# A change to a kernel

A Trainium2 kernel in Tile. Each change is traced through the code before it is run; then its result is given, and at the end why.

## The inputs

The reference program's inputs, by name, type and shape:

~~~text
L0_attn_x: float32 [2, 4096, 256]
L0_attn_time_mix_k: float32 [256]
L0_attn_time_mix_v: float32 [256]
L0_attn_time_mix_r: float32 [256]
L0_attn_W_k: float32 [256, 256]
L0_attn_W_v: float32 [256, 256]
L0_attn_W_r: float32 [256, 256]
L0_attn_W_o: float32 [256, 256]
L0_attn_time_decay: float32 [256]
L0_attn_time_first: float32 [256]
L0_ffn_w1_w: float32 [1024, 256]
L0_ffn_w1_s: float32 [1024]
L0_ffn_w2_w: float32 [1024, 256]
L0_ffn_w2_s: float32 [1024]
L0_ffn_h1_w: float32 [1024, 1024]
L0_ffn_h1_s: float32 [1024]
L0_ffn_h2_w: float32 [1024, 1024]
L0_ffn_h2_s: float32 [1024]
L0_ffn_w3_w: float32 [256, 1024]
L0_ffn_w3_s: float32 [256]
~~~

## The kernel

This version passes the check below.

~~~python
from contextlib import ExitStack
import concourse.bass as bass
import concourse.tile as tile
from concourse import mybir
from concourse._compat import with_exitstack
F32 = mybir.dt.float32
F32R = mybir.dt.float32r
AF = mybir.ActivationFunctionType
ALU = mybir.AluOpType
P = 128
B, T, D, HID = 2, 4096, 256, 1024
TS = 512
ND = D // P
NH = HID // P
NT = T // TS
PIECE = 512
LN_EPS = 1e-5
NEG_CLAMP = -30.0
WKV_EPS = 1e-9
LOG_ZERO = -3.0e38
MK, MV, MR, DECAY, FIRST, S3 = (ND * n for n in range(6))
S1, S2, SH1, SH2 = (6 * ND + NH * n for n in range(4))
NVEC = 6 * ND + 4 * NH
@with_exitstack
def tile_rwkv_block(
    ctx: ExitStack,
    tc: tile.TileContext,
    x: bass.AP,
    vecs: bass.AP,
    w_attn: bass.AP,
    w1: bass.AP,
    w2: bass.AP,
    h1: bass.AP,
    h2: bass.AP,
    w3: bass.AP,
    out: bass.AP,
):
    nc = tc.nc
    flags = ctx.enter_context(tc.tile_pool(name="flags", bufs=1))
    with ExitStack() as inner:
        inexact = split_block(inner, tc, flags, x, vecs, w_attn, w1, w2, h1, h2, w3, out)
    count = nc.values_load(inexact, min_val=0, max_val=1)
    with tc.If(count > 0):
        with ExitStack() as inner:
            general_block(inner, tc, x, vecs, w_attn, w1, w2, h1, h2, w3, out)
def split_block(ctx, tc, flags, x, vecs, w_attn, w1, w2, h1, h2, w3, out):
    nc = tc.nc
    tensor, vector, scalar = nc.tensor, nc.vector, nc.scalar
    const = ctx.enter_context(tc.tile_pool(name="const", bufs=1))
    xpool = ctx.enter_context(tc.tile_pool(name="x", bufs=3))
    wide = ctx.enter_context(tc.tile_pool(name="wide", bufs=4))
    one = ctx.enter_context(tc.tile_pool(name="one", bufs=1))
    tmp = ctx.enter_context(tc.tile_pool(name="tmp", bufs=3))
    hid = ctx.enter_context(tc.tile_pool(name="hid", bufs=16))
    stream = ctx.enter_context(tc.tile_pool(name="stream", bufs=3))
    dram = ctx.enter_context(tc.tile_pool(name="dram", bufs=1, space=bass.MemoryType.DRAM))
    ps_attn = ctx.enter_context(tc.tile_pool(name="ps_attn", bufs=3, space=bass.MemoryType.PSUM))
    ps_ffn = ctx.enter_context(tc.tile_pool(name="ps_ffn", bufs=5, space=bass.MemoryType.PSUM))
    tiles = [(b, n) for b in range(B) for n in range(NT)]
    def hbm(t, b, n):
        return t[b, :, n * TS : (n + 1) * TS].rearrange("(h p) t -> p h t", p=P)
    def load_x(i):
        x_sb = xpool.tile([P, ND, TS], F32, tag="x", name="x_sb")
        nc.sync.dma_start(out=x_sb, in_=hbm(x, *tiles[i]))
        return x_sb
    loaded = {0: load_x(0)}
    vec = const.tile([P, NVEC], F32, name="vec")
    nc.sync.dma_start(out=vec, in_=vecs)
    wa_sb = const.tile([P, 4, ND, D], F32, name="wa_sb")
    nc.sync.dma_start(out=wa_sb, in_=w_attn)
    w1_sb = const.tile([P, ND, HID], F32R, name="w1_sb")
    w2_sb = const.tile([P, ND, HID], F32R, name="w2_sb")
    h1_sb = const.tile([P, NH, HID], F32R, name="h1_sb")
    w3_sb = const.tile([P, NH, D], F32R, name="w3_sb")
    h2_hbm = dram.tile([NH, P, NH, P], F32R, name="h2_hbm")
    for sb, src in ((w1_sb, w1), (w2_sb, w2), (h1_sb, h1)):
        nc.gpsimd.dma_start(out=sb, in_=src)
    for f in range(NH):
        nc.gpsimd.dma_start(out=h2_hbm[f], in_=h2[:, :, f * P : (f + 1) * P])
    nc.gpsimd.dma_start(out=w3_sb, in_=w3)
    mean_w = const.tile([P, P], F32, name="mean_w")
    vector.memset(mean_w, 1.0 / D)
    mean_wr = const.tile([P, P], F32R, name="mean_wr")
    scalar.activation(mean_wr, mean_w, AF.Copy)
    eps = const.tile([P, 1], F32, name="eps")
    vector.memset(eps, LN_EPS)
    unmix = const.tile([P, 3 * ND], F32, name="unmix")
    vector.tensor_scalar(unmix, vec[:, 0 : 3 * ND], -1.0, 1.0, ALU.mult, ALU.add)
    prev = const.tile([P, ND, 1], F32, name="prev")
    log_max = const.tile([P, ND], F32, name="log_max")
    numer = const.tile([P, ND], F32, name="numer")
    pieces = []
    for sb, src in ((w1_sb, w1), (w2_sb, w2), (h1_sb, h1), (w3_sb, w3)):
        n = src.shape[1] * src.shape[2] // PIECE
        sb, src = (t.rearrange("p a b -> p (a b)") for t in (sb, src))
        pieces += [(sb[:, k * PIECE : (k + 1) * PIECE], src[:, k * PIECE : (k + 1) * PIECE]) for k in range(n)]
    rounded = const.tile([P, len(pieces) + NH * (NH * P // PIECE)], F32, name="rounded")
    found = iter(range(rounded.shape[1]))
    def compare(kept, given, shape):
        raw = tmp.tile(shape, F32, tag="full", name="raw")
        nc.sync.dma_start(out=raw, in_=given)
        j = next(found)
        vector.scalar_tensor_tensor(
            raw, raw, 1.0, kept.bitcast(F32), ALU.mult, ALU.not_equal, accum_out=rounded[:, j : j + 1]
        )
    def col(base, j):
        return vec[:, base + j : base + j + 1]
    def product(psum, weights, src):
        n = len(src)
        for c in range(n):
            tensor.matmul(psum, weights(c), src[c], start=c == 0, stop=c == n - 1)
    def split_product(psum, weights, src):
        n = len(src)
        for c in range(n):
            hi, lo = src[c]
            tensor.matmul(psum, weights(c), hi, start=c == 0, stop=False)
            tensor.matmul(psum, weights(c), lo, start=False, stop=c == n - 1)
    def split(hi, lo, full):
        scalar.activation(hi, full, AF.Copy)
        vector.tensor_tensor(lo, full, hi.bitcast(F32), ALU.subtract)
    def average(psum, both, busy):
        if busy:
            parts = one.tile([P, 2, TS], F32R, tag="sc", name="parts")
            split(parts[:, 0, :], parts[:, 1, :], both)
            split_product(psum, lambda c: mean_wr, [(parts[:, 0, :], parts[:, 1, :])])
        else:
            tensor.matmul(psum, mean_w, both, start=True, stop=True)
    def layernorm(src, xc, busy):
        both = one.tile([P, TS], F32, tag="both", name="both")
        vector.tensor_tensor(both, src[:, 0, :], src[:, 1, :], ALU.add)
        mean = ps_attn.tile([P, TS], F32, tag="pa", name="mean")
        average(mean, both, busy)
        for h in range(ND):
            vector.tensor_tensor(xc[:, h, :], src[:, h, :], mean, ALU.subtract)
        yield
        sq = wide.tile([P, ND, TS], F32, tag="wide", name="sq")
        scalar.activation(sq, xc, AF.Square)
        vector.tensor_tensor(sq[:, 0, :], sq[:, 0, :], sq[:, 1, :], ALU.add)
        var = ps_attn.tile([P, TS], F32, tag="pa", name="var")
        average(var, sq[:, 0, :], busy)
        rstd = one.tile([P, TS], F32, tag="both", name="rstd")
        scalar.activation(rstd, var, AF.Sqrt, bias=eps)
        yield
        vector.reciprocal(rstd, rstd)
        for h in range(ND):
            vector.tensor_tensor(xc[:, h, :], xc[:, h, :], rstd, ALU.mult)
        yield
    def wkv(h, k, v, r, y, first):
        w, u = col(DECAY, h), col(FIRST, h)
        lm = one.tile([P, TS + 1], F32, tag="lm", name="lm")
        num = one.tile([P, TS + 1], F32, tag="num", name="num")
        if first:
            vector.memset(lm[:, 0:1], LOG_ZERO)
            vector.memset(num[:, 0:1], 0.0)
        else:
            vector.tensor_copy(lm[:, 0:1], log_max[:, h : h + 1])
            vector.tensor_copy(num[:, 0:1], numer[:, h : h + 1])
        vector.tensor_tensor_scan(
            lm[:, 1:], w.to_broadcast([P, TS]), k, lm[:, 0:1], ALU.add, ALU.max
        )
        vector.tensor_copy(log_max[:, h : h + 1], lm[:, TS:])
        old = lm[:, :TS]
        sc = one.tile([P, 2, TS], F32, tag="sc", name="sc")
        vector.scalar_tensor_tensor(sc[:, 1, :], old, w, k, ALU.add, ALU.subtract)
        vector.tensor_scalar(sc[:, 0, :], sc[:, 1, :], NEG_CLAMP, 0.0, ALU.max, ALU.min)
        vector.tensor_scalar(sc[:, 1, :], sc[:, 1, :], 0.0, -NEG_CLAMP, ALU.max, ALU.min)
        scalar.activation(sc[:, 0, :], sc[:, 0, :], AF.Exp)
        scalar.activation(sc[:, 1, :], sc[:, 1, :], AF.Exp, scale=-1.0)
        so = one.tile([P, 2, TS], F32, tag="so", name="so")
        vector.scalar_tensor_tensor(so[:, 1, :], k, u, old, ALU.add, ALU.subtract)
        vector.tensor_scalar(so[:, 1, :], so[:, 1, :], NEG_CLAMP, -NEG_CLAMP, ALU.max, ALU.min)
        scalar.activation(so[:, 0, :], so[:, 1, :], AF.Sigmoid, scale=-1.0)
        scalar.activation(so[:, 1, :], so[:, 1, :], AF.Sigmoid)
        yield
        vector.tensor_tensor(sc[:, 1, :], sc[:, 1, :], v, ALU.mult)
        vector.tensor_tensor_scan(
            num[:, 1:], sc[:, 0, :], sc[:, 1, :], num[:, 0:1], ALU.mult, ALU.add
        )
        vector.tensor_copy(numer[:, h : h + 1], num[:, TS:])
        yield
        vector.tensor_tensor(so[:, 0, :], so[:, 0, :], num[:, :TS], ALU.mult)
        vector.tensor_tensor(so[:, 1, :], so[:, 1, :], v, ALU.mult)
        yield
        vector.tensor_tensor(so[:, 0, :], so[:, 0, :], so[:, 1, :], ALU.add)
        vector.tensor_tensor(y[:, h, :], so[:, 0, :], r, ALU.mult)
        yield
    def attention(i, got):
        first = tiles[i][1] == 0
        x_sb = loaded.pop(i)
        if i + 1 < len(tiles):
            loaded[i + 1] = load_x(i + 1)
        xn = one.tile([P, ND, TS + 1], F32, tag="xn", name="xn")
        if first:
            vector.memset(xn[:, :, 0:1], 0.0)
        else:
            vector.tensor_copy(xn[:, :, 0:1], prev)
        yield from layernorm(x_sb, xn[:, :, 1:], i > 0)
        vector.tensor_copy(prev, xn[:, :, TS:])
        mixed = []
        for m in range(3):
            mx = wide.tile([P, ND, TS], F32, tag="wide", name="mx")
            for h in range(ND):
                j = m * ND + h
                vector.tensor_scalar(mx[:, h, :], xn[:, h, :TS], unmix[:, j : j + 1], None, ALU.mult)
                vector.scalar_tensor_tensor(
                    mx[:, h, :], xn[:, h, 1:], vec[:, j : j + 1], mx[:, h, :], ALU.mult, ALU.add
                )
            mixed.append([mx[:, h, :] for h in range(ND)])
            yield
        yield
        y = wide.tile([P, ND, TS], F32, tag="wide", name="y")
        for h in range(ND):
            kvr = []
            for m, name in enumerate("kvr"):
                ps = ps_attn.tile([P, TS], F32, tag="pa", name="ps_" + name)
                product(ps, lambda c, m=m: wa_sb[:, m, c, h * P : (h + 1) * P], mixed[m])
                sb = one.tile([P, TS], F32, tag=name, name=name)
                scalar.activation(sb, ps, AF.Sigmoid if name == "r" else AF.Copy)
                kvr.append(sb)
            yield
            yield from wkv(h, *kvr, y, first)
        for h in range(ND):
            ps = ps_attn.tile([P, TS], F32, tag="pa", name="ps_o")
            product(
                ps,
                lambda c: wa_sb[:, 3, c, h * P : (h + 1) * P],
                [y[:, c, :] for c in range(ND)],
            )
            vector.tensor_tensor(x_sb[:, h, :], x_sb[:, h, :], ps, ALU.add)
        yield
        x2 = wide.tile([P, ND, TS], F32, tag="wide", name="x2")
        yield from layernorm(x_sb, x2, i > 0)
        x2_hi = one.tile([P, ND, TS], F32R, tag="x2_hi", name="x2_hi")
        x2_lo = one.tile([P, ND, TS], F32R, tag="x2_lo", name="x2_lo")
        split(x2_hi, x2_lo, x2)
        got[i] = (x_sb, [(x2_hi[:, c, :], x2_lo[:, c, :]) for c in range(ND)])
    def hidden():
        return (
            hid.tile([P, TS], F32R, tag="hi", name="hi"),
            hid.tile([P, TS], F32R, tag="lo", name="lo"),
        )
    def ffn(i, x1, x2):
        if i > 0:
            for kept, given in pieces[2 * (i - 1) : 2 * i]:
                compare(kept, given, [P, PIECE])
        ha = []
        for f in range(NH):
            fs = slice(f * P, (f + 1) * P)
            pa = ps_ffn.tile([P, TS], F32, tag="pf", name="pa")
            split_product(pa, lambda c: w1_sb[:, c, fs], x2)
            pb = ps_ffn.tile([P, TS], F32, tag="pf", name="pb")
            split_product(pb, lambda c: w2_sb[:, c, fs], x2)
            full = tmp.tile([P, TS], F32, tag="full", name="gated")
            scalar.activation(full, pa, AF.Silu, scale=col(S1, f))
            vector.scalar_tensor_tensor(full, pb, col(S2, f), full, ALU.mult, ALU.mult)
            hi, lo = hidden()
            split(hi, lo, full)
            ha.append((hi, lo))
            yield
        for layer, scales in enumerate((SH1, SH2)):
            src, ha = ha, []
            for f in range(NH):
                fs = slice(f * P, (f + 1) * P)
                if layer == 1:
                    block = stream.tile([P, NH, P], F32R, tag="h2", name="h2_sb")
                    nc.sync.dma_start(out=block.bitcast(F32), in_=h2_hbm[f].bitcast(F32))
                ps = ps_ffn.tile([P, TS], F32, tag="pf", name="ph")
                split_product(ps, lambda c: block[:, c, :] if layer else h1_sb[:, c, fs], src)
                hi, lo = hidden()
                scalar.activation(hi, ps, AF.Gelu, scale=col(scales, f))
                full = tmp.tile([P, TS], F32, tag="full", name="full")
                scalar.activation(full, ps, AF.Gelu, scale=col(scales, f))
                vector.tensor_tensor(lo, full, hi.bitcast(F32), ALU.subtract)
                ha.append((hi, lo))
                if layer == 1 and i == f + 1:
                    n = PIECE // P
                    for c in range(0, NH, n):
                        compare(block[:, c : c + n, :], h2[:, c : c + n, fs], [P, n, P])
                yield
        for h in range(ND):
            ps = ps_ffn.tile([P, TS], F32, tag="pf", name="po")
            split_product(ps, lambda c: w3_sb[:, c, h * P : (h + 1) * P], ha)
            vector.scalar_tensor_tensor(
                x1[:, h, :], ps, col(S3, h), x1[:, h, :], ALU.mult, ALU.add
            )
            yield
        nc.sync.dma_start(out=hbm(out, *tiles[i]), in_=x1)
    got = {}
    for _ in attention(0, got):
        pass
    for i in range(len(tiles)):
        ahead = attention(i + 1, got) if i + 1 < len(tiles) else iter(())
        for _ in ffn(i, *got.pop(i)):
            next(ahead, None)
        for _ in ahead:
            pass
        if i == NH:
            assert len(pieces) <= 2 * (len(tiles) - 1)
    total = flags.tile([P, 1], F32, name="total")
    vector.tensor_reduce(total, rounded, mybir.AxisListType.X, ALU.add)
    everywhere = ps_attn.tile([P, 1], F32, tag="pa", name="everywhere")
    tensor.matmul(everywhere, mean_w, total, start=True, stop=True)
    inexact = flags.tile([P, 1], mybir.dt.int32, name="inexact")
    vector.tensor_scalar(inexact, everywhere, 0.0, None, ALU.is_gt)
    return inexact[0:1, 0:1]
def general_block(
    ctx: ExitStack,
    tc: tile.TileContext,
    x: bass.AP,
    vecs: bass.AP,
    w_attn: bass.AP,
    w1: bass.AP,
    w2: bass.AP,
    h1: bass.AP,
    h2: bass.AP,
    w3: bass.AP,
    out: bass.AP,
):
    nc = tc.nc
    tensor, vector, scalar = nc.tensor, nc.vector, nc.scalar
    const = ctx.enter_context(tc.tile_pool(name="const", bufs=1))
    xpool = ctx.enter_context(tc.tile_pool(name="x", bufs=2))
    wide = ctx.enter_context(tc.tile_pool(name="wide", bufs=4))
    one = ctx.enter_context(tc.tile_pool(name="one", bufs=1))
    two = ctx.enter_context(tc.tile_pool(name="two", bufs=2))
    hid = ctx.enter_context(tc.tile_pool(name="hid", bufs=2))
    ps_attn = ctx.enter_context(tc.tile_pool(name="ps_attn", bufs=3, space=bass.MemoryType.PSUM))
    ps_ffn = ctx.enter_context(tc.tile_pool(name="ps_ffn", bufs=5, space=bass.MemoryType.PSUM))
    tiles = [(b, n) for b in range(B) for n in range(NT)]
    def hbm(t, b, n):
        return t[b, :, n * TS : (n + 1) * TS].rearrange("(h p) t -> p h t", p=P)
    def load_x(i):
        x_sb = xpool.tile([P, ND, TS], F32, tag="x", name="x_sb")
        nc.sync.dma_start(out=x_sb, in_=hbm(x, *tiles[i]))
        return x_sb
    loaded = {0: load_x(0)}
    vec = const.tile([P, NVEC], F32, name="vec")
    nc.sync.dma_start(out=vec, in_=vecs)
    wa_sb = const.tile([P, 4, ND, D], F32, name="wa_sb")
    nc.sync.dma_start(out=wa_sb, in_=w_attn)
    w1_sb = const.tile([P, ND, HID], F32, name="w1_sb")
    w2_sb = const.tile([P, ND, HID], F32, name="w2_sb")
    h1_sb = const.tile([P, NH, HID], F32, name="h1_sb")
    h2_sb = const.tile([P, NH, HID], F32, name="h2_sb")
    w3_sb = const.tile([P, NH, D], F32, name="w3_sb")
    for sb, src in ((w1_sb, w1), (w2_sb, w2), (h1_sb, h1), (h2_sb, h2), (w3_sb, w3)):
        nc.sync.dma_start(out=sb, in_=src)
    mean_w = const.tile([P, P], F32, name="mean_w")
    vector.memset(mean_w, 1.0 / D)
    eps = const.tile([P, 1], F32, name="eps")
    vector.memset(eps, LN_EPS)
    unmix = const.tile([P, 3 * ND], F32, name="unmix")
    vector.tensor_scalar(unmix, vec[:, 0 : 3 * ND], -1.0, 1.0, ALU.mult, ALU.add)
    prev = const.tile([P, ND, 1], F32, name="prev")
    log_max = const.tile([P, ND], F32, name="log_max")
    numer = const.tile([P, ND], F32, name="numer")
    def col(base, j):
        return vec[:, base + j : base + j + 1]
    def product(psum, weights, src):
        n = len(src)
        for c in range(n):
            tensor.matmul(psum, weights(c), src[c], start=c == 0, stop=c == n - 1)
    def layernorm(src, dst, xc):
        mean = ps_attn.tile([P, TS], F32, tag="pa", name="mean")
        product(mean, lambda c: mean_w, [src[:, h, :] for h in range(ND)])
        for h in range(ND):
            vector.tensor_tensor(xc[:, h, :], src[:, h, :], mean, ALU.subtract)
        yield
        sq = wide.tile([P, ND, TS], F32, tag="wide", name="sq")
        scalar.activation(sq, xc, AF.Square)
        var = ps_attn.tile([P, TS], F32, tag="pa", name="var")
        product(var, lambda c: mean_w, [sq[:, h, :] for h in range(ND)])
        rstd = one.tile([P, TS], F32, tag="rstd", name="rstd")
        scalar.activation(rstd, var, AF.Sqrt, bias=eps)
        yield
        vector.reciprocal(rstd, rstd)
        for h in range(ND):
            vector.tensor_tensor(dst[:, h, :], xc[:, h, :], rstd, ALU.mult)
        yield
    def wkv(h, k, v, r, y, first):
        w, u = col(DECAY, h), col(FIRST, h)
        lm = one.tile([P, TS + 1], F32, tag="lm", name="lm")
        num = one.tile([P, TS + 1], F32, tag="num", name="num")
        if first:
            vector.memset(lm[:, 0:1], LOG_ZERO)
            vector.memset(num[:, 0:1], 0.0)
        else:
            vector.tensor_copy(lm[:, 0:1], log_max[:, h : h + 1])
            vector.tensor_copy(num[:, 0:1], numer[:, h : h + 1])
        vector.tensor_tensor_scan(
            lm[:, 1:], w.to_broadcast([P, TS]), k, lm[:, 0:1], ALU.add, ALU.max
        )
        vector.tensor_copy(log_max[:, h : h + 1], lm[:, TS:])
        old, new = lm[:, :TS], lm[:, 1:]
        sc = two.tile([P, 2, TS], F32, tag="sc", name="sc")
        vector.scalar_tensor_tensor(sc[:, 0, :], old, w, new, ALU.add, ALU.subtract)
        vector.tensor_tensor(sc[:, 1, :], k, new, ALU.subtract)
        vector.tensor_scalar(sc, sc, NEG_CLAMP, None, ALU.max)
        scalar.activation(sc, sc, AF.Exp)
        peak = one.tile([P, TS], F32, tag="peak", name="peak")
        vector.scalar_tensor_tensor(peak, k, u, old, ALU.add, ALU.max)
        so = two.tile([P, 2, TS], F32, tag="sc", name="so")
        vector.tensor_tensor(so[:, 0, :], old, peak, ALU.subtract)
        vector.scalar_tensor_tensor(so[:, 1, :], k, u, peak, ALU.add, ALU.subtract)
        vector.tensor_scalar(so, so, NEG_CLAMP, None, ALU.max)
        scalar.activation(so, so, AF.Exp)
        yield
        vector.tensor_tensor(sc[:, 1, :], sc[:, 1, :], v, ALU.mult)
        vector.tensor_tensor_scan(
            num[:, 1:], sc[:, 0, :], sc[:, 1, :], num[:, 0:1], ALU.mult, ALU.add
        )
        vector.tensor_copy(numer[:, h : h + 1], num[:, TS:])
        den = one.tile([P, TS], F32, tag="den", name="den")
        vector.tensor_tensor(den, so[:, 0, :], so[:, 1, :], ALU.add)
        vector.tensor_scalar(den, den, WKV_EPS, None, ALU.add)
        yield
        vector.reciprocal(den, den)
        vector.tensor_tensor(so[:, 0, :], so[:, 0, :], num[:, :TS], ALU.mult)
        vector.tensor_tensor(so[:, 1, :], so[:, 1, :], v, ALU.mult)
        yield
        vector.tensor_tensor(so[:, 0, :], so[:, 0, :], so[:, 1, :], ALU.add)
        vector.tensor_tensor(so[:, 0, :], so[:, 0, :], den, ALU.mult)
        vector.tensor_tensor(y[:, h, :], so[:, 0, :], r, ALU.mult)
        yield
    def attention(i, got):
        first = tiles[i][1] == 0
        x_sb = loaded.pop(i)
        if i + 1 < len(tiles):
            loaded[i + 1] = load_x(i + 1)
        xn = one.tile([P, ND, TS + 1], F32, tag="xn", name="xn")
        if first:
            vector.memset(xn[:, :, 0:1], 0.0)
        else:
            vector.tensor_copy(xn[:, :, 0:1], prev)
        xc = wide.tile([P, ND, TS], F32, tag="wide", name="xc")
        yield from layernorm(x_sb, xn[:, :, 1:], xc)
        vector.tensor_copy(prev, xn[:, :, TS:])
        mixed = []
        for m in range(3):
            mx = wide.tile([P, ND, TS], F32, tag="wide", name="mx")
            for h in range(ND):
                j = m * ND + h
                part = one.tile([P, TS], F32, tag="part", name="part")
                vector.tensor_scalar(part, xn[:, h, :TS], unmix[:, j : j + 1], None, ALU.mult)
                vector.scalar_tensor_tensor(
                    mx[:, h, :], xn[:, h, 1:], vec[:, j : j + 1], part, ALU.mult, ALU.add
                )
            mixed.append([mx[:, h, :] for h in range(ND)])
            yield
        y = wide.tile([P, ND, TS], F32, tag="wide", name="y")
        for h in range(ND):
            kvr = []
            for m, name in enumerate("kvr"):
                ps = ps_attn.tile([P, TS], F32, tag="pa", name="ps_" + name)
                product(ps, lambda c, m=m: wa_sb[:, m, c, h * P : (h + 1) * P], mixed[m])
                sb = one.tile([P, TS], F32, tag=name, name=name)
                scalar.activation(sb, ps, AF.Sigmoid if name == "r" else AF.Copy)
                kvr.append(sb)
            yield
            yield from wkv(h, *kvr, y, first)
        x1 = two.tile([P, ND, TS], F32, tag="x1", name="x1")
        for h in range(ND):
            ps = ps_attn.tile([P, TS], F32, tag="pa", name="ps_o")
            product(
                ps,
                lambda c: wa_sb[:, 3, c, h * P : (h + 1) * P],
                [y[:, c, :] for c in range(ND)],
            )
            vector.tensor_tensor(x1[:, h, :], x_sb[:, h, :], ps, ALU.add)
        yield
        x2 = one.tile([P, ND, TS], F32, tag="x2", name="x2")
        yield from layernorm(x1, x2, x2)
        got[i] = (x1, x2)
    def ffn(i, x1, x2):
        src = [x2[:, c, :] for c in range(ND)]
        ha = hid.tile([P, NH, TS], F32, tag="hid", name="ha")
        for f in range(NH):
            fs = slice(f * P, (f + 1) * P)
            pa = ps_ffn.tile([P, TS], F32, tag="pf", name="pa")
            product(pa, lambda c: w1_sb[:, c, fs], src)
            pb = ps_ffn.tile([P, TS], F32, tag="pf", name="pb")
            product(pb, lambda c: w2_sb[:, c, fs], src)
            gate = two.tile([P, TS], F32, tag="gate", name="gate")
            scalar.activation(gate, pa, AF.Silu, scale=col(S1, f))
            vector.scalar_tensor_tensor(ha[:, f, :], pb, col(S2, f), gate, ALU.mult, ALU.mult)
            yield
        for weights, scales in ((h1_sb, SH1), (h2_sb, SH2)):
            src = [ha[:, c, :] for c in range(NH)]
            ha = hid.tile([P, NH, TS], F32, tag="hid", name="ha")
            for f in range(NH):
                ps = ps_ffn.tile([P, TS], F32, tag="pf", name="ph")
                product(ps, lambda c: weights[:, c, f * P : (f + 1) * P], src)
                scalar.activation(ha[:, f, :], ps, AF.Gelu, scale=col(scales, f))
                yield
        src = [ha[:, c, :] for c in range(NH)]
        for h in range(ND):
            ps = ps_ffn.tile([P, TS], F32, tag="pf", name="po")
            product(ps, lambda c: w3_sb[:, c, h * P : (h + 1) * P], src)
            vector.scalar_tensor_tensor(
                x1[:, h, :], ps, col(S3, h), x1[:, h, :], ALU.mult, ALU.add
            )
            yield
        nc.sync.dma_start(out=hbm(out, *tiles[i]), in_=x1)
    got = {}
    for _ in attention(0, got):
        pass
    for i in range(len(tiles)):
        ahead = attention(i + 1, got) if i + 1 < len(tiles) else iter(())
        for _ in ffn(i, *got.pop(i)):
            next(ahead, None)
        for _ in ahead:
            pass
def kernel(**inputs):
    import numpy as _np
    import concourse.bacc as _bacc
    import concourse.tile as _tile
    from concourse.bass_utils import run_bass_kernel_spmd as _run
    given = {k: _np.asarray(v) for k, v in inputs.items()}
    def vector(name):
        return given[name].reshape(-1, P).T
    def weights(name):
        w = given[name]
        return w.T.reshape(-1, P, w.shape[0]).transpose(1, 0, 2)
    arrays = {
        "x": given["L0_attn_x"].transpose(0, 2, 1),
        "vecs": _np.concatenate(
            [vector("L0_attn_time_" + n) for n in ("mix_k", "mix_v", "mix_r", "decay", "first")]
            + [vector(f"L0_ffn_{n}_s") for n in ("w3", "w1", "w2", "h1", "h2")],
            axis=1,
        ),
        "w_attn": _np.stack([weights("L0_attn_W_" + n) for n in "kvro"], axis=1),
    }
    for n in ("w1", "w2", "h1", "h2", "w3"):
        arrays[n] = weights(f"L0_ffn_{n}_w")
    arrays = {f"in_{n}": _np.ascontiguousarray(a) for n, a in arrays.items()}
    nc = _bacc.Bacc("TRN2", target_bir_lowering=False, num_devices=1)
    args = [nc.dram_tensor(n, a.shape, F32, kind="ExternalInput").ap() for n, a in arrays.items()]
    args.append(nc.dram_tensor("out", (B, D, T), F32, kind="ExternalOutput").ap())
    with _tile.TileContext(nc) as tc:
        tile_rwkv_block(tc, *args)
    r = _run(nc, [arrays], core_ids=[0])
    return _np.ascontiguousarray(_np.asarray(r.results[0]["out"]).transpose(0, 2, 1))
~~~

## The check

Each version is built for the chip and then run in the instruction-level simulator with its race detector on. The run must end, and the outputs must be finite and agree with the reference within bounds. A version can fail by a data race, a semaphore race, a deadlock, NaN or inf, wrong values, a read of memory that it has not written, or a refusal by the build. The simulator fills memory that was never written with NaN and refuses most reads of bytes that still belong to an earlier tile. Tile gives a tile its slot at its first write; tiles of one tag take their slots in the order in which the code first writes them, while other ready work may be reordered; a deadlock over slots is found when the kernel is built.

## Change 1, to the kernel above

~~~diff
--- before.py
+++ after.py
@@ -55,19 +55,31 @@
     stream = ctx.enter_context(tc.tile_pool(name="stream", bufs=3))
     dram = ctx.enter_context(tc.tile_pool(name="dram", bufs=1, space=bass.MemoryType.DRAM))
     ps_attn = ctx.enter_context(tc.tile_pool(name="ps_attn", bufs=3, space=bass.MemoryType.PSUM))
-    ps_ffn = ctx.enter_context(tc.tile_pool(name="ps_ffn", bufs=5, space=bass.MemoryType.PSUM))
+    ps_sum = ctx.enter_context(tc.tile_pool(name="ps_sum", bufs=1, space=bass.MemoryType.PSUM))
+    ps_ffn = ctx.enter_context(tc.tile_pool(name="ps_ffn", bufs=4, space=bass.MemoryType.PSUM))
     tiles = [(b, n) for b in range(B) for n in range(NT)]
     def hbm(t, b, n):
         return t[b, :, n * TS : (n + 1) * TS].rearrange("(h p) t -> p h t", p=P)
-    def load_x(i):
+    whole = slice(0, TS)
+    halves = [slice(k * TS // 2, (k + 1) * TS // 2) for k in range(2)]
+    def load_x(i, pieces=((nc.gpsimd, whole),)):
         x_sb = xpool.tile([P, ND, TS], F32, tag="x", name="x_sb")
-        nc.sync.dma_start(out=x_sb, in_=hbm(x, *tiles[i]))
+        for queue, p in pieces:
+            queue.dma_start(out=x_sb[:, :, p], in_=hbm(x, *tiles[i])[:, :, p])
         return x_sb
-    loaded = {0: load_x(0)}
+    ident = hid.tile([P, P], F32, tag="hi", name="ident")
+    nc.gpsimd.memset(ident, 0.0)
+    nc.gpsimd.affine_select(
+        out=ident, in_=ident, compare_op=ALU.not_equal, fill=1.0, base=0, pattern=[[-1, P]], channel_multiplier=1
+    )
+    loaded = {0: load_x(0, list(zip((nc.sync, nc.scalar), halves)))}
     vec = const.tile([P, NVEC], F32, name="vec")
     nc.sync.dma_start(out=vec, in_=vecs)
     wa_sb = const.tile([P, 4, ND, D], F32, name="wa_sb")
-    nc.sync.dma_start(out=wa_sb, in_=w_attn)
+    nc.scalar.dma_start(out=wa_sb[:, 0], in_=w_attn[:, 0])
+    loaded[1] = load_x(1, [(nc.sync, whole)])
+    for m in range(1, 4):
+        nc.sync.dma_start(out=wa_sb[:, m], in_=w_attn[:, m])
     w1_sb = const.tile([P, ND, HID], F32R, name="w1_sb")
     w2_sb = const.tile([P, ND, HID], F32R, name="w2_sb")
     h1_sb = const.tile([P, NH, HID], F32R, name="h1_sb")
@@ -81,9 +93,20 @@
     mean_w = const.tile([P, P], F32, name="mean_w")
     vector.memset(mean_w, 1.0 / D)
     mean_wr = const.tile([P, P], F32R, name="mean_wr")
-    scalar.activation(mean_wr, mean_w, AF.Copy)
+    vector.tensor_copy(mean_wr, mean_w)
     eps = const.tile([P, 1], F32, name="eps")
     vector.memset(eps, LN_EPS)
+    root = const.tile([P, 1], F32, name="root")
+    def load_sqrt_table():
+        return scalar.activation(root, eps, AF.Sqrt)
+    load_sqrt_table()
+    unread = ps_attn.tile([P, TS], F32, tag="pa", name="unread")
+    def keep_warm(n):
+        for _ in range(n):
+            tensor.matmul(
+                unread.rearrange("p (a b) -> p a b", b=P), mean_wr, mean_wr.unsqueeze(1).to_broadcast([P, TS // P, P]),
+                start=True, stop=True,
+            )
     unmix = const.tile([P, 3 * ND], F32, name="unmix")
     vector.tensor_scalar(unmix, vec[:, 0 : 3 * ND], -1.0, 1.0, ALU.mult, ALU.add)
     prev = const.tile([P, ND, 1], F32, name="prev")
@@ -98,7 +121,7 @@
     found = iter(range(rounded.shape[1]))
     def compare(kept, given, shape):
         raw = tmp.tile(shape, F32, tag="full", name="raw")
-        nc.sync.dma_start(out=raw, in_=given)
+        nc.gpsimd.dma_start(out=raw, in_=given)
         j = next(found)
         vector.scalar_tensor_tensor(
             raw, raw, 1.0, kept.bitcast(F32), ALU.mult, ALU.not_equal, accum_out=rounded[:, j : j + 1]
@@ -115,134 +138,251 @@
             hi, lo = src[c]
             tensor.matmul(psum, weights(c), hi, start=c == 0, stop=False)
             tensor.matmul(psum, weights(c), lo, start=False, stop=c == n - 1)
+    marks = {}
     def split(hi, lo, full):
         scalar.activation(hi, full, AF.Copy)
-        vector.tensor_tensor(lo, full, hi.bitcast(F32), ALU.subtract)
-    def average(psum, both, busy):
-        if busy:
-            parts = one.tile([P, 2, TS], F32R, tag="sc", name="parts")
-            split(parts[:, 0, :], parts[:, 1, :], both)
-            split_product(psum, lambda c: mean_wr, [(parts[:, 0, :], parts[:, 1, :])])
-        else:
-            tensor.matmul(psum, mean_w, both, start=True, stop=True)
-    def layernorm(src, xc, busy):
-        both = one.tile([P, TS], F32, tag="both", name="both")
+        marks["split"] = vector.tensor_tensor(lo, full, hi.bitcast(F32), ALU.subtract)
+    def average(psum, both):
+        pieces = one.tile([P, 2, TS], F32R, tag="sums", name="sums")
+        split(pieces[:, 0, :], pieces[:, 1, :], both)
+        split_product(psum, lambda c: mean_wr, [(pieces[:, 0, :], pieces[:, 1, :])])
+    def layernorm(src, new_xc, tag, pause=False):
+        both = one.tile([P, TS], F32, tag=tag, name="both")
+        mean = ps_sum.tile([P, TS], F32, tag="ps", name="mean")
         vector.tensor_tensor(both, src[:, 0, :], src[:, 1, :], ALU.add)
-        mean = ps_attn.tile([P, TS], F32, tag="pa", name="mean")
-        average(mean, both, busy)
+        average(mean, both)
+        if pause:
+            yield
+        xc = new_xc()
         for h in range(ND):
             vector.tensor_tensor(xc[:, h, :], src[:, h, :], mean, ALU.subtract)
         yield
         sq = wide.tile([P, ND, TS], F32, tag="wide", name="sq")
+        var = ps_sum.tile([P, TS], F32, tag="ps", name="var")
+        rstd = one.tile([P, TS], F32, tag=tag, name="rstd")
         scalar.activation(sq, xc, AF.Square)
         vector.tensor_tensor(sq[:, 0, :], sq[:, 0, :], sq[:, 1, :], ALU.add)
-        var = ps_attn.tile([P, TS], F32, tag="pa", name="var")
-        average(var, sq[:, 0, :], busy)
-        rstd = one.tile([P, TS], F32, tag="both", name="rstd")
+        average(var, sq[:, 0, :])
         scalar.activation(rstd, var, AF.Sqrt, bias=eps)
         yield
         vector.reciprocal(rstd, rstd)
         for h in range(ND):
             vector.tensor_tensor(xc[:, h, :], xc[:, h, :], rstd, ALU.mult)
         yield
-    def wkv(h, k, v, r, y, first):
+    def wkv(h, k, v, r, y, first, alone=False):
         w, u = col(DECAY, h), col(FIRST, h)
-        lm = one.tile([P, TS + 1], F32, tag="lm", name="lm")
-        num = one.tile([P, TS + 1], F32, tag="num", name="num")
+        def pair(tag):
+            if alone and h:
+                return [hid.tile([P, TS], F32, tag=t, name=tag) for t in ("hi", "lo")]
+            both = one.tile([P, 2, TS], F32, tag=tag, name=tag)
+            return [both[:, k, :] for k in range(2)]
+        def states(tag):
+            pool, t = (stream, "h2") if alone and h else (one, tag)
+            return pool.tile([P, TS + 1], F32, tag=t, name=tag)
+        lm, num = states("lm"), states("num")
         if first:
             vector.memset(lm[:, 0:1], LOG_ZERO)
             vector.memset(num[:, 0:1], 0.0)
         else:
             vector.tensor_copy(lm[:, 0:1], log_max[:, h : h + 1])
             vector.tensor_copy(num[:, 0:1], numer[:, h : h + 1])
-        vector.tensor_tensor_scan(
-            lm[:, 1:], w.to_broadcast([P, TS]), k, lm[:, 0:1], ALU.add, ALU.max
-        )
+        sc = pair("sc")
+        so = pair("so")
+        vector.tensor_tensor_scan(lm[:, 1:], w.to_broadcast([P, TS]), k, lm[:, 0:1], ALU.add, ALU.max)
+        vector.scalar_tensor_tensor(sc[1], lm[:, 0:TS], w, k, ALU.add, ALU.subtract)
+        vector.tensor_scalar(sc[0], sc[1], NEG_CLAMP, 0.0, ALU.max, ALU.min)
+        vector.tensor_scalar(sc[1], sc[1], 0.0, -NEG_CLAMP, ALU.max, ALU.min)
+        scalar.activation(sc[0], sc[0], AF.Exp)
+        scalar.activation(sc[1], sc[1], AF.Exp, scale=-1.0)
+        vector.scalar_tensor_tensor(so[1], k, u, lm[:, 0:TS], ALU.add, ALU.subtract)
+        vector.tensor_scalar(so[1], so[1], NEG_CLAMP, -NEG_CLAMP, ALU.max, ALU.min)
         vector.tensor_copy(log_max[:, h : h + 1], lm[:, TS:])
-        old = lm[:, :TS]
-        sc = one.tile([P, 2, TS], F32, tag="sc", name="sc")
-        vector.scalar_tensor_tensor(sc[:, 1, :], old, w, k, ALU.add, ALU.subtract)
-        vector.tensor_scalar(sc[:, 0, :], sc[:, 1, :], NEG_CLAMP, 0.0, ALU.max, ALU.min)
-        vector.tensor_scalar(sc[:, 1, :], sc[:, 1, :], 0.0, -NEG_CLAMP, ALU.max, ALU.min)
-        scalar.activation(sc[:, 0, :], sc[:, 0, :], AF.Exp)
-        scalar.activation(sc[:, 1, :], sc[:, 1, :], AF.Exp, scale=-1.0)
-        so = one.tile([P, 2, TS], F32, tag="so", name="so")
-        vector.scalar_tensor_tensor(so[:, 1, :], k, u, old, ALU.add, ALU.subtract)
-        vector.tensor_scalar(so[:, 1, :], so[:, 1, :], NEG_CLAMP, -NEG_CLAMP, ALU.max, ALU.min)
-        scalar.activation(so[:, 0, :], so[:, 1, :], AF.Sigmoid, scale=-1.0)
-        scalar.activation(so[:, 1, :], so[:, 1, :], AF.Sigmoid)
-        yield
-        vector.tensor_tensor(sc[:, 1, :], sc[:, 1, :], v, ALU.mult)
-        vector.tensor_tensor_scan(
-            num[:, 1:], sc[:, 0, :], sc[:, 1, :], num[:, 0:1], ALU.mult, ALU.add
-        )
+        if alone:
+            yield
+        scalar.activation(so[0], so[1], AF.Sigmoid, scale=-1.0)
+        scalar.activation(so[1], so[1], AF.Sigmoid)
+        marks["sigmoid"] = scalar.activation(r, r, AF.Sigmoid)
+        yield
+        vector.tensor_tensor(sc[1], sc[1], v, ALU.mult)
+        vector.tensor_tensor_scan(num[:, 1:], sc[0], sc[1], num[:, 0:1], ALU.mult, ALU.add)
         vector.tensor_copy(numer[:, h : h + 1], num[:, TS:])
         yield
-        vector.tensor_tensor(so[:, 0, :], so[:, 0, :], num[:, :TS], ALU.mult)
-        vector.tensor_tensor(so[:, 1, :], so[:, 1, :], v, ALU.mult)
-        yield
-        vector.tensor_tensor(so[:, 0, :], so[:, 0, :], so[:, 1, :], ALU.add)
-        vector.tensor_tensor(y[:, h, :], so[:, 0, :], r, ALU.mult)
-        yield
-    def attention(i, got):
-        first = tiles[i][1] == 0
+        vector.tensor_tensor(so[0], so[0], num[:, 0:TS], ALU.mult)
+        vector.tensor_tensor(so[1], so[1], v, ALU.mult)
+        vector.tensor_tensor(so[0], so[0], so[1], ALU.add)
+        for p in halves if alone and h else [whole]:
+            vector.tensor_tensor(y[:, h, p], so[0][:, p], r[:, p], ALU.mult)
+        yield
+    def normalise(i):
         x_sb = loaded.pop(i)
         if i + 1 < len(tiles):
             loaded[i + 1] = load_x(i + 1)
-        xn = one.tile([P, ND, TS + 1], F32, tag="xn", name="xn")
-        if first:
-            vector.memset(xn[:, :, 0:1], 0.0)
-        else:
-            vector.tensor_copy(xn[:, :, 0:1], prev)
-        yield from layernorm(x_sb, xn[:, :, 1:], i > 0)
-        vector.tensor_copy(prev, xn[:, :, TS:])
+        xn = []
+        def new_xn():
+            xn.append(one.tile([P, ND, TS + 1], F32, tag="xn", name="xn"))
+            if tiles[i][1] == 0:
+                vector.memset(xn[0][:, :, 0:1], 0.0)
+            else:
+                vector.tensor_copy(xn[0][:, :, 0:1], prev)
+            return xn[0][:, :, 1:]
+        yield from layernorm(x_sb, new_xn, "rstd1", pause=i == 1)
+        vector.tensor_copy(prev, xn[0][:, :, TS:])
+        normal[i] = (x_sb, xn[0])
+    def attention(i):
+        first = tiles[i][1] == 0
+        x_sb, xn = normal.pop(i)
         mixed = []
         for m in range(3):
             mx = wide.tile([P, ND, TS], F32, tag="wide", name="mx")
             for h in range(ND):
                 j = m * ND + h
-                vector.tensor_scalar(mx[:, h, :], xn[:, h, :TS], unmix[:, j : j + 1], None, ALU.mult)
+                vector.tensor_scalar(mx[:, h, :], xn[:, h, 0:TS], unmix[:, j : j + 1], None, ALU.mult)
                 vector.scalar_tensor_tensor(
                     mx[:, h, :], xn[:, h, 1:], vec[:, j : j + 1], mx[:, h, :], ALU.mult, ALU.add
                 )
-            mixed.append([mx[:, h, :] for h in range(ND)])
-            yield
-        yield
+            mixed.append(mx)
+            yield
         y = wide.tile([P, ND, TS], F32, tag="wide", name="y")
         for h in range(ND):
             kvr = []
             for m, name in enumerate("kvr"):
                 ps = ps_attn.tile([P, TS], F32, tag="pa", name="ps_" + name)
-                product(ps, lambda c, m=m: wa_sb[:, m, c, h * P : (h + 1) * P], mixed[m])
-                sb = one.tile([P, TS], F32, tag=name, name=name)
-                scalar.activation(sb, ps, AF.Sigmoid if name == "r" else AF.Copy)
-                kvr.append(sb)
+                product(
+                    ps, lambda c: wa_sb[:, m, c, h * P : (h + 1) * P], [mixed[m][:, c, :] for c in range(ND)]
+                )
+                kvr.append(ps)
             yield
             yield from wkv(h, *kvr, y, first)
         for h in range(ND):
             ps = ps_attn.tile([P, TS], F32, tag="pa", name="ps_o")
-            product(
-                ps,
-                lambda c: wa_sb[:, 3, c, h * P : (h + 1) * P],
-                [y[:, c, :] for c in range(ND)],
-            )
+            product(ps, lambda c: wa_sb[:, 3, c, h * P : (h + 1) * P], [y[:, c, :] for c in range(ND)])
             vector.tensor_tensor(x_sb[:, h, :], x_sb[:, h, :], ps, ALU.add)
         yield
         x2 = wide.tile([P, ND, TS], F32, tag="wide", name="x2")
-        yield from layernorm(x_sb, x2, i > 0)
+        yield from layernorm(x_sb, lambda: x2, "rstd2")
         x2_hi = one.tile([P, ND, TS], F32R, tag="x2_hi", name="x2_hi")
         x2_lo = one.tile([P, ND, TS], F32R, tag="x2_lo", name="x2_lo")
         split(x2_hi, x2_lo, x2)
         got[i] = (x_sb, [(x2_hi[:, c, :], x2_lo[:, c, :]) for c in range(ND)])
+    def bank(k, name):
+        pool, tag = ((ps_sum, "ps"), (ps_ffn, "pf"))[k]
+        return pool.tile([P, TS], F32, tag=tag, name=name)
+    def first_layernorm(src, xc):
+        means = []
+        for k, p in enumerate(halves):
+            mean = bank(k, "mean")[:, 0 : TS // 2]
+            for h in range(ND):
+                marks["mean"] = tensor.matmul(mean, mean_w, src[:, h, p], start=h == 0, stop=h == ND - 1)
+            means.append(mean)
+        yield
+        sq = wide.tile([P, ND, TS], F32, tag="wide", name="sq")
+        for mean, p in zip(means, halves):
+            for h in range(ND):
+                marks["sub"] = vector.tensor_tensor(xc[:, h, p], src[:, h, p], mean, ALU.subtract)
+            marks["square"] = scalar.activation(sq[:, :, p], xc[:, :, p], AF.Square)
+        yield
+        varis = []
+        for p in halves:
+            var = bank(1, "var")
+            for b in range(TS // 2 // P):
+                t = slice(p.start + b * P, p.start + (b + 1) * P)
+                for h in range(ND):
+                    tensor.matmul(var[:, b : b + 1], sq[:, h, t], mean_w[:, 0:1], start=h == 0, stop=h == ND - 1)
+            varis.append(var)
+        for k, (p, var) in enumerate(zip(halves, varis)):
+            each = tmp.tile([P, TS // 2 // P], F32, tag="each", name="each")
+            scalar.activation(each, var[:, 0 : TS // 2 // P], AF.Sqrt, bias=eps)
+            vector.reciprocal(each, each)
+            rstd = bank(k, "rstd")
+            for b in range(TS // 2 // P):
+                marks["rstd"] = tensor.matmul(
+                    rstd[:, b * P : (b + 1) * P], each[:, b : b + 1].to_broadcast([P, P]), ident,
+                    start=True, stop=True,
+                )
+            for h in range(ND):
+                vector.tensor_tensor(xc[:, h, p], xc[:, h, p], rstd[:, 0 : TS // 2], ALU.mult)
+            yield
+    def first_tile():
+        x_sb = loaded.pop(0)
+        xn = wide.tile([P, ND, TS], F32, tag="wide", name="xn0")
+        norm = first_layernorm(x_sb, xn)
+        for _ in range(3):
+            next(norm)
+            yield
+        run(norm)
+        vector.tensor_copy(prev, xn[:, :, TS - 1 :])
+        yield
+        scaled = []
+        with tc.issue_after(marks["square"].ins):
+            for m in range(3):
+                pair = []
+                for tag, factors in (("hi", vec), ("lo", unmix)):
+                    ws = hid.tile([P, ND, D], F32, tag=tag, name="ws")
+                    for c in range(ND):
+                        j = m * ND + c
+                        scalar.activation(ws[:, c, :], wa_sb[:, m, c, :], AF.Copy, scale=factors[:, j : j + 1])
+                    pair.append(ws)
+                scaled.append(pair)
+        def mixed_product(ps, m, h, p):
+            now, then = (ws[:, :, h * P : (h + 1) * P] for ws in scaled[m])
+            late = slice(max(p.start, 1), p.stop)
+            early = slice(late.start - 1, late.stop - 1)
+            tensor.matmul(ps[:, p], now[:, 0, :], xn[:, 0, p], start=True, stop=False)
+            for c in range(ND):
+                tensor.matmul(ps[:, late], then[:, c, :], xn[:, c, early], start=False, stop=False)
+            tensor.matmul(ps[:, p], now[:, 1, :], xn[:, 1, p], start=False, stop=True)
+        kvr = [[], []]
+        for m, name in enumerate("kvr"):
+            for h in range(ND):
+                pool, tag = (ps_ffn, "pf") if h else (ps_attn, "pa")
+                ps = pool.tile([P, TS], F32, tag=tag, name="ps_" + name)
+                for p in halves if m == h == 0 else [whole]:
+                    mixed_product(ps, m, h, p)
+                kvr[h].append(ps)
+        y = wide.tile([P, ND, TS], F32, tag="wide", name="y")
+        sides = [wkv(h, *kvr[h], y, True, alone=True) for h in range(ND)]
+        for _ in range(4):
+            for side in sides:
+                next(side)
+        for side in sides:
+            run(side)
+        with tc.issue_after(marks["sigmoid"].ins):
+            load_sqrt_table()
+        banks = [
+            [pool.tile([P, TS], F32, tag=tag, name="ps_o") for pool, tag in kinds]
+            for kinds in (((ps_attn, "pa"), (ps_attn, "pa")), ((ps_attn, "pa"), (ps_ffn, "pf")))
+        ]
+        for c in range(ND):
+            for ps_of, p in zip(banks, halves):
+                for h in range(ND):
+                    tensor.matmul(
+                        ps_of[h][:, p], wa_sb[:, 3, c, h * P : (h + 1) * P], y[:, c, p], start=c == 0, stop=c == ND - 1
+                    )
+        for ps_of, p in zip(banks, halves):
+            for h in range(ND):
+                vector.tensor_tensor(x_sb[:, h, p], x_sb[:, h, p], ps_of[h][:, p], ALU.add)
+        x2 = wide.tile([P, ND, TS], F32, tag="wide", name="x2")
+        x2_hi = one.tile([P, ND, TS], F32R, tag="x2_hi", name="x2_hi")
+        x2_lo = one.tile([P, ND, TS], F32R, tag="x2_lo", name="x2_lo")
+        norm = first_layernorm(x_sb, x2)
+        next(norm)
+        with tc.issue_after(marks["mean"].ins):
+            keep_warm(4)
+        for _ in range(2):
+            next(norm)
+        for p in halves:
+            run(norm) if p is halves[1] else next(norm)
+            split(x2_hi[:, :, p], x2_lo[:, :, p], x2[:, :, p])
+        with tc.issue_after(marks["rstd"].ins):
+            keep_warm(5)
+        got[0] = (x_sb, [(x2_hi[:, c, :], x2_lo[:, c, :]) for c in range(ND)])
     def hidden():
         return (
             hid.tile([P, TS], F32R, tag="hi", name="hi"),
             hid.tile([P, TS], F32R, tag="lo", name="lo"),
         )
     def ffn(i, x1, x2):
-        if i > 0:
-            for kept, given in pieces[2 * (i - 1) : 2 * i]:
-                compare(kept, given, [P, PIECE])
+        checks = pieces[2 * (i - 1) : 2 * i] if i > 0 else []
         ha = []
         for f in range(NH):
             fs = slice(f * P, (f + 1) * P)
@@ -272,6 +412,8 @@
                 scalar.activation(full, ps, AF.Gelu, scale=col(scales, f))
                 vector.tensor_tensor(lo, full, hi.bitcast(F32), ALU.subtract)
                 ha.append((hi, lo))
+                if layer == 0 and f % 4 == 0 and checks:
+                    compare(*checks.pop(), [P, PIECE])
                 if layer == 1 and i == f + 1:
                     n = PIECE // P
                     for c in range(0, NH, n):
@@ -284,18 +426,36 @@
                 x1[:, h, :], ps, col(S3, h), x1[:, h, :], ALU.mult, ALU.add
             )
             yield
-        nc.sync.dma_start(out=hbm(out, *tiles[i]), in_=x1)
-    got = {}
-    for _ in attention(0, got):
-        pass
+        nc.gpsimd.dma_start(out=hbm(out, *tiles[i]), in_=x1)
+    def run(steps):
+        for _ in steps:
+            pass
+    normal, got = {}, {}
+    here, second = first_tile(), normalise(1)
+    keep_warm(7)
+    for _ in range(2):
+        next(here)
+    with tc.issue_after(marks["sub"].ins):
+        next(second)
+    for _ in range(2):
+        next(here)
+    next(second)
+    run(here)
+    with tc.issue_after(marks["split"].ins):
+        next(second)
     for i in range(len(tiles)):
-        ahead = attention(i + 1, got) if i + 1 < len(tiles) else iter(())
-        for _ in ffn(i, *got.pop(i)):
-            next(ahead, None)
-        for _ in ahead:
-            pass
-        if i == NH:
-            assert len(pieces) <= 2 * (len(tiles) - 1)
+        ahead = attention(i + 1) if i + 1 < len(tiles) else iter(())
+        further = normalise(i + 2) if i + 2 < len(tiles) else iter(())
+        for step, _ in enumerate(ffn(i, *got.pop(i))):
+            if i == 0 and step % 2:
+                next(second, None)
+            if step >= NH:
+                next(ahead, None)
+            if step > 2 * NH - 2 and step % 2:
+                next(further, None)
+        run(ahead)
+        run(further)
+    assert len(pieces) <= 2 * (len(tiles) - 1)
     total = flags.tile([P, 1], F32, name="total")
     vector.tensor_reduce(total, rounded, mybir.AxisListType.X, ALU.add)
     everywhere = ps_attn.tile([P, 1], F32, tag="pa", name="everywhere")
~~~

### Trace

1. The diff, in order.
   - Pools: `ps_ffn` goes from 5 to 4 banks and `ps_sum` (1) is added.
   - `load_x` takes queues and column pieces. `ident` takes a `hi` slot. Loads of x and `wa_sb` are split, and tile 1 is loaded early.
   - `mean_wr` is written by Vector. New: `root`, and `unread` (tag `pa`) with `keep_warm`.
   - `compare` and the output store move to the gpsimd queue.
   - `average` always splits, through tag `sums`. `layernorm` uses `ps` and tags `rstd1`/`rstd2`.
   - `wkv` reads k, v, r in PSUM. `attention` is split into `normalise` and `attention`.
   - `first_layernorm` and `first_tile` are new. The checks in `ffn` move into layer 0, and the driver loop is rebuilt.

2. PSUM totals 3+1+4 = 8 banks. Every tile is at most [128,512] fp32, 2 KiB, so the build has room.

3. SBUF is close, so it is added in bytes per partition, small tiles padded to 32.
   - Constants: wa 8192, w1 8192, w2 8192, h1 32768, w3 8192 = 65536. The two mean tiles are 1024, vec 192, rounded 192, and six small tiles 192. Sum 67136.
   - x 12288, wide 16384, hid 65536, stream 12288, tmp 6144 plus `each` 96, flags 64.
   - `one`: sums 4096, rstd1 and rstd2 4096, sc and so 8192, lm and num 4160, xn 4128, x2 pair 8192 = 32864.
   - Total 212800, against about 208 KiB. Removing k, v, r (6144) pays exactly for `sums` and the second 2048-byte tag, so growth is only `root` and `each`, 128 bytes. It fits narrowly.

4. Does `unread` starve `pa`? It takes a slot at `keep_warm(7)` and is last written by `keep_warm(5)` at the end of `first_tile`, leaving two slots.
   - k0 and v0 take them, and r0 must wait. k0's readers are the scan, `sc[1]` and `so[1]`; none needs r0. They run on Vector with slots of lm, sc and so free, so k0 is released and r0 proceeds.
   - h=1 goes to `pf`: k1, v1, r1, three of four.

5. The output banks ask for three `pa` tiles, A, B (half 0) and C (half 1), plus D in `pf`. The code writes c=0 for A, B, C, D and then c=1. With `unread` held, C's first write waits for A's release. A's release needs A's c=1 matmul, later in the code, and then the add into `x_sb`. That matmul depends on `y[:, 1, half 0]` and wa, not on C. It is ready work of an already placed tile and may pass C. Tag order A, B, C is kept, so no cycle arises.

6. The single `ps` slot: the code order is mean0, tile 1's mean, rstd0, mean0', rstd0', tile 1's var. rstd0 is traced in the third `next(here)`, while the readers of tile 1's mean are traced only at the second `next(second)`. Do those readers depend on rstd0? They read x tile 1 and `mean` and write `xn[0][:, :, 1:]`. Column 0 comes from `prev`, which copies column 511 of xn0. That column needs only half 1, whose rstd uses `bank(1)`, a `pf` slot. Even if the copy must come first, no path returns to rstd0.

7. Is `prev` written before it is read? `first_tile` yields three times inside the loop; its fourth `next` runs the norm out and executes `vector.tensor_copy(prev, xn[:, :, TS - 1 :])`. The following `next(second)` passes the pause and reads it. The order is right.

8. `first_layernorm` arithmetic: var uses `sq[:, h, t]` as stationary, 128 tokens, and `mean_w[:, 0:1]` moving, giving token variances down the partitions. The rstd matmul with broadcast `each` and `ident` gives out[m,n] = each[n]. Ident keeps 0 where p-j is nonzero and fills 1 elsewhere. Each column group finishes before the next `start` in that bank; the Trainium skill's PSUM page says such a start clears bits, not data.

9. `mixed_product`: half 0 has late 1:256 and early 0:255; half 1 has late 256:512 and early 255:511; whole has late 1:512. The first matmul covers all of p, so later adds land on set bits. Column 0 gets no previous token, equal to the former zero column. The halves' groups are sequential.

10. PSUM operands in `wkv`: each Vector instruction takes only one of k, v, r, beside SBUF lm, sc or so, which meets the skill's limit of one PSUM tensor input. `scalar.activation(r, r, AF.Sigmoid)` writes fp32 in PSUM, legal for ScalarE. GpSimd touches only SBUF and DMA.

11. `wide` and slots in steady state. ffn yields 8+16+2 = 26 steps. Attention starts at step 8: mx at 8-10, k/v/r h0 at 11, y h0 at 14, h1 at 15, ps_o at 19. `normalise(i+2)` starts at 15, after xn's last mx read. Its `sq`, at 17, follows mx×3 and y, and waits for an mx released by the h1 products. Those products need h0's banks, already read by step 14. No cycle.

12. x slots: `normalise(2)` at i=0 loads x3, which waits for x0's store, traced later on the same gpsimd queue. Tile 3 is first read in i=1, so the store does not depend on that load and may be placed first.

13. `normal[1]`: second's mult is at step 1 and its end at step 3, before attention(1) pops at step 8. The middle trip i=7 makes tile 8: `tiles[8][1]` is 0, so column 0 and the states are memset. At i=15 both generators are empty.

14. `rounded`: `f % 4 == 0` pops at f=0 and 4, two per tile; i=1..14 gives 28, and h2 blocks give 16, so all 44 columns are written before the reduce.

15. Borrowed tags: `ident`, three `ws` and two h1 halves use 6 of 16 `hi` slots; `ws` is 2048 bytes, equal to the slot. lm1 and num1 use two of three 4096-byte `h2` slots. `root` and `unread` are written and never read. The `issue_after` edges point only to instructions traced earlier.

16. No fault is found. The riskiest access is rstd0 in the lone `ps` bank beneath tile 1's mean, closed by `vector.tensor_tensor(xc[:, h, :], src[:, h, :], mean, ALU.subtract)`, independent of rstd0. The tight C bank and the narrow SBUF margin are the remaining risks. The version is expected to pass.

Verdict before the run: it passes the check (chance of passing: 80 in 100).

### Result

The version passed the check.

## Why change 1 passed

A near version read memory that it had not written, or went out of bounds:

~~~text
RuntimeError: Attempt to read data for sbuf tensor prev_135 (id: 20) accessed memory that's uninitialized
~~~

From that version to this one:

~~~diff
--- before.py
+++ after.py
@@ -306,6 +306,11 @@
         x_sb = loaded.pop(0)
         xn = wide.tile([P, ND, TS], F32, tag="wide", name="xn0")
-        yield from first_layernorm(x_sb, xn)
+        norm = first_layernorm(x_sb, xn)
+        for _ in range(3):
+            next(norm)
+            yield
+        run(norm)
         vector.tensor_copy(prev, xn[:, :, TS - 1 :])
+        yield
         scaled = []
         with tc.issue_after(marks["square"].ins):
~~~

The easiest place to break was `prev`, the last normalised column of tile 0. Tile 1 copies it in `new_xn` with `vector.tensor_copy(xn[0][:, :, 0:1], prev)`, during the second `next(second)`. That follows exactly four `next(here)`.

`first_layernorm` itself yields four times: after the means, after the squares, and once per half. In the near version, `yield from first_layernorm(x_sb, xn)` passed all four to the driver. The fourth `next(here)` therefore stopped after half 1's multiply, before `vector.tensor_copy(prev, xn[:, :, TS - 1 :])`. Tile 1's copy was traced with no earlier writer of `prev`, which is what the message reports: sbuf tensor `prev_135` read while uninitialized.

In this version `for _ in range(3)` forwards three yields. The fourth `next(here)` meets `run(norm)`, then the copy into `prev`, then the added `yield`. The write is now traced before the read, so Tile can make the read depend on it.

The deciding rule is Tile's, not the chip's: Tile derives dependencies from traced accesses, so a generator that supplies a value must be advanced past its write before its consumer is advanced to the step that reads it. The slot orders in `ps` and `pa` also held, as the passing run shows.

The trace in hindsight. The forecast was right. Step 7 decided it: it counted three yields in the loop and placed the copy into `prev` in the fourth `next`. That placement is what the near version lacked.

Step 13 is false in part: "The middle trip i=7 makes tile 8: `tiles[8][1]` is 0, so column 0 and the states are memset." Trip 7 runs `attention(8)` and its states, but column 0 is memset in `normalise(8)`, run by trip 6 as `normalise(i + 2)`.

The byte total 212800, the 26 steps and the 44 columns recount correctly. Steps 5, 6 and 12 leaned on the builder placing ready work past a slot wait; the build and run settle those doubts. Step 16 ranked the `ps` bank above `prev`.

To carry over. When a change interleaves generators by hand-counted `next` calls, count every yield, those forwarded by `yield from` included, and check that each carried tile such as `prev` is written before the consumer's step that reads it.
